# Tighter slot schedule for the edge-placement pieces, with the room checks queued into free slots

A Trainium2 kernel in Tile, reviewed for correctness before it was run.

## The reference

~~~python
import numpy as np
import jax
import jax.numpy as jnp
def _softmax(x, axis=-1):
    return jax.nn.softmax(x, axis=axis)
def _gelu(x):
    return jax.nn.gelu(x, approximate=True)
def _silu(x):
    return jax.nn.silu(x)
def _sigmoid(x):
    return jax.nn.sigmoid(x)
def _layernorm(x, axis=-1, eps=1e-05):
    m = jnp.mean(x, axis=axis, keepdims=True)
    v = jnp.var(x, axis=axis, keepdims=True)
    return (x - m) / jnp.sqrt(v + eps)
def _scatter_add(tgt, idx, src, axis=0):
    return tgt.at[idx].add(src)
def _segment_sum(src, seg, n):
    return jax.ops.segment_sum(src, seg, n)
kernel_name = 'mk_gnn_resnorm_d1_gnn_r8_3df9fb'
def setup_inputs(seed: int=0):
    np.random.seed(seed)
    _w = jnp.asarray
    def _rec_inputs():
        import jax
        import jax.numpy as jnp
        _gk = jax.random.key(seed)
        x = -0.0006008 + 1.001 * jax.random.normal(jax.random.fold_in(_gk, 1), (6250, 128), jnp.float32)
        src = jax.random.randint(jax.random.fold_in(_gk, 2), (100000,), 0, 6250, jnp.int32)
        dst = jax.random.randint(jax.random.fold_in(_gk, 3), (100000,), 0, 6250, jnp.int32)
        _o = jnp.argsort(dst, stable=True)
        src = src[_o]
        dst = dst[_o]
        edge_attr_128 = 0.000167468 + 1.0002 * jax.random.normal(jax.random.fold_in(_gk, 11), (100000, 128), jnp.float32)
        return (x, src, dst, edge_attr_128)
    x, src, dst, edge_attr_128 = _rec_inputs()
    def _L0_gnn_setup():
        import jax, jax.numpy as jnp
        import numpy as np
        N_NODES = 2500
        N_EDGES = 40000
        D = 128
        LN_EPS = 1e-05
        key = jax.random.key(seed)
        k1, k2, k3, k4 = jax.random.split(key, 4)
        x = jax.random.normal(k1, (N_NODES, D), dtype=jnp.float32)
        edge_index = jax.random.randint(k2, (2, N_EDGES), 0, N_NODES, dtype=jnp.int64)
        edge_attr = jax.random.normal(k3, (N_EDGES, D), dtype=jnp.float32)
        W = jax.random.normal(k4, (3 * D, D), dtype=jnp.float32) / np.sqrt(3 * D)
        b = jnp.zeros((D,), dtype=jnp.float32)
        gamma = jnp.ones((D,), dtype=jnp.float32)
        beta = jnp.zeros((D,), dtype=jnp.float32)
        return {'x': x, 'edge_index': edge_index, 'edge_attr': edge_attr, 'W': W, 'b': b, 'gamma': gamma, 'beta': beta}
    _L0_gnn_all = _L0_gnn_setup()
    _L0_gnn_in = {k: v for k, v in _L0_gnn_all.items() if k in ('W', 'b', 'gamma', 'beta')}
    del _L0_gnn_all
    return {'x': x, 'src': src, 'dst': dst, 'edge_attr_128': edge_attr_128, 'L0_gnn_W': _L0_gnn_in['W'], 'L0_gnn_b': _L0_gnn_in['b'], 'L0_gnn_gamma': _L0_gnn_in['gamma'], 'L0_gnn_beta': _L0_gnn_in['beta']}
def reference(x, src, dst, edge_attr_128, L0_gnn_W, L0_gnn_b, L0_gnn_gamma, L0_gnn_beta):
    import jax
    import jax.numpy as jnp
    def _L0_gnn_ref(x, edge_index, edge_attr, W, b, gamma, beta):
        import jax, jax.numpy as jnp
        import numpy as np
        N_NODES = 2500
        N_EDGES = 40000
        D = 128
        LN_EPS = 1e-05
        row, col = (edge_index[0], edge_index[1])
        msg_in = jnp.concatenate([x[row], x[col], edge_attr], axis=-1)
        h = msg_in @ W + b
        mu = jnp.mean(h, axis=-1, keepdims=True)
        var = jnp.mean(jnp.square(h - mu), axis=-1, keepdims=True)
        h = (h - mu) * jax.lax.rsqrt(var + LN_EPS) * gamma + beta
        msg = jax.nn.relu(h)
        out = jax.ops.segment_sum(msg, row, num_segments=x.shape[0])
        return out
    edge_index = jnp.stack([src, dst])
    x = _layernorm(x + _L0_gnn_ref(x, edge_index, edge_attr_128, L0_gnn_W, L0_gnn_b, L0_gnn_gamma, L0_gnn_beta), axis=-1)
    return x
_drawn_inputs = setup_inputs
def setup_inputs(seed=0):
    import zlib
    import numpy as np
    out = dict(_drawn_inputs(seed))
    spreads = {'L0_gnn_b': (0.0, 0.1), 'L0_gnn_gamma': (1.0, 0.2), 'L0_gnn_beta': (0.0, 0.1)}
    factors = {}
    for name, (base, spread) in spreads.items():
        noise = np.random.default_rng([zlib.crc32(name.encode()), seed]).standard_normal(out[name].shape)
        drawn = base * np.exp(spread * noise) if base else spread * noise
        out[name] = jnp.asarray(drawn.astype(out[name].dtype))
    for name, factor in factors.items():
        out[name] = (out[name] * factor).astype(out[name].dtype)
    return out
~~~

## The kernel before

This version passed the check below.

Parts that the change does not touch are left out, as marked.

~~~python
from contextlib import ExitStack
import concourse.bass as bass
import concourse.tile as tile
from concourse import mybir
from concourse._compat import with_exitstack
from concourse.masks import make_identity
F32 = mybir.dt.float32
BF16 = mybir.dt.bfloat16
F16 = mybir.dt.float16
I32 = mybir.dt.int32
AF = mybir.ActivationFunctionType
ALU = mybir.AluOpType
AX = mybir.AxisListType
P = 128
D = 128
LN_EPS = 1e-5
N = 6250
E = 100000
TILES = 782
LAST = E - (TILES - 1) * P
NB, BN = 50, 125
RUN = 8
NPAD = 6400
PT = 4
WN = 42
TABLES = [(0, 128), (0, 512), (0, 1536), (0, NPAD)]
PIECES = 196
TABLE_FROM = [0, 3, 13, 45, PIECES]
HALF = PIECES // 2
BANKS = {"hp": 2, "sel": 3, "tr": 1}
SPLITS = [(168, 4, 320, [12, 24, 44, 44, 44]),
          (168, 4, 320, [42, 42, 42, 42]),
          (168, 4, 320, [42, 42, 42, 42]),
          (120, 3, 192, [40, 40, 40]),
          (80, 2, 128, [40, 40]),
          (78, 2, 128, [39, 39])]
EARLY = 19
TMAX = 44
BY_PE = 4
FN = 2
LAST_Y = 6
PG = 7
PG_AT = 192
XG = 4
ROW = 132
ACW = 130
MAGIC = 12582912.0
BIG = 1.0e4
def first_tiles():
    out = [0]
    for n, _, _, _ in SPLITS:
        out.append(out[-1] + n)
    assert out[-1] == TILES
    return out
def dram_ap(t, offset, ap):
    return bass.AP(tensor=t.tensor, offset=t.offset + offset, ap=ap)
def col_bc(t, n):
    return t.unsqueeze(2).to_broadcast([t.shape[0], t.shape[1], n])
def row_bc(t, n):
    return t.unsqueeze(1).to_broadcast([t.shape[0], n, t.shape[1]])
def flat(t):
    return t.rearrange("p t d -> p (t d)")
def fast_path(ctx, tc, io, bad_d):
    nc = tc.nc
    first_tile = first_tiles()
    const = ctx.enter_context(tc.tile_pool(name="const", bufs=1))
    dram = ctx.enter_context(tc.tile_pool(name="dram", bufs=1, space=bass.MemoryType.DRAM))
    psum = ctx.enter_context(tc.tile_pool(name="psum", bufs=1, space=bass.MemoryType.PSUM))
    xb_d = [dram.tile([3, hi - lo, D], BF16, name=f"xb_d{k}") for k, (lo, hi) in enumerate(TABLES)]
    written = mybir.DependencyInfo(mybir.DependencyClass.Sync, mybir.DependencyReason.DATA)
    done = []
    def pe(i, cost=1):
        done.append((i.ins, cost))
        return i
    drel_d = dram.tile([PIECES, PT * P], BF16, name="drel_d")
    sorted_d = [dram.tile([NB * k * P + 2 * (n - k) * P, ROW], F32, name=f"sorted{s}")
                for s, (n, k, _, _) in enumerate(SPLITS)]
    tabs = ctx.enter_context(tc.tile_pool(name="tabs", bufs=1))
    place_pool = ctx.enter_context(tc.tile_pool(name="place", bufs=1))
    edge = ctx.enter_context(tc.tile_pool(name="edge", bufs=2))
    early = ExitStack()
    setup = early.enter_context(tc.tile_pool(name="setup", bufs=1))
    proj_pool = early.enter_context(tc.tile_pool(name="proj", bufs=2))
    xT_of = {}
    def load_x(g, k, queue=nc.sync):
        xT = proj_pool.tile([P, XG * P], F32, name="xT", bufs=3)
        n = min(XG * P, (NPAD, TABLES[2][1])[k] - g * XG * P)
        queue.dma_start(xT[:, :n], io[("xT", "xN")[k]][:, g * XG * P:g * XG * P + n])
        xT_of[g, k] = xT
    n0 = SPLITS[0][3][0]
    b_bc = const.tile([P, D], F32, name="b_bc")
    gamma_row = const.tile([1, D], F32, name="gamma_row")
    gamma_bc = const.tile([P, D], F32, name="gamma_bc")
    beta_bc = const.tile([P, D], F32, name="beta_bc")
    w3 = const.tile([P, 3, D], F32, name="w3")
    w_in = io["W"].rearrange("(k p) d -> p k d", p=P)
    src_i = setup.tile([P, TILES], I32, name="src_i")
    dst_i = setup.tile([HALF, 2, PT * P], I32, name="dst_i")
    base_i = setup.tile([1, PIECES], I32, name="base_i")
    eps = const.tile([P, 1], F32, name="eps")
    nc.vector.memset(eps, LN_EPS)
    order = ExitStack()
    order.enter_context(tc.manual_schedule(engines={
        mybir.EngineType.Activation, mybir.EngineType.SP}))
    nc.scalar.dma_start(w3[:, 1, :], w_in[:, 1, :])
    nc.sync.dma_start(gamma_row, dram_ap(io["gamma"], 0, [[0, 1], [1, D]]))
    load_x(0, 1, nc.scalar)
    nc.sync.dma_start(src_i[:, :8 * n0], io["srcT"][:, :8 * n0])
    nc.scalar.dma_start(w3[:, 2, :], w_in[:, 2, :])
    nc.sync.dma_start(dst_i, io["dstC"])
    nc.scalar.dma_start(base_i, io["base"])
    warm = const.tile([P, 1], F32, name="warm")
    nc.scalar.activation(warm, eps, AF.Sqrt)
    order.close()
    def late_loads():
        nc.scalar.dma_start(w3[:, 0, :], w_in[:, 0, :])
        for t, v in ((b_bc, io["b"]), (beta_bc, io["beta"]), (gamma_bc, io["gamma"])):
            nc.scalar.dma_start(t, dram_ap(v, 0, [[0, P], [1, D]]))
    iota_i = const.tile([P, P], I32, name="iota_i")
    nc.gpsimd.iota(iota_i, pattern=[[1, P]], base=0, channel_multiplier=0)
    part_i = const.tile([P, 1], I32, name="part_i")
    nc.gpsimd.iota(part_i, pattern=[[1, 1]], base=0, channel_multiplier=1)
    ident = const.tile([P, P], F32, name="ident")
    make_identity(nc, ident)
    row_i = setup.tile([2, P], I32, name="row_i")
    nc.gpsimd.iota(row_i, pattern=[[0, P]], base=0, channel_multiplier=1)
    second_row = const.tile([2, P], BF16, name="second_row")
    nc.gpsimd.tensor_copy(second_row, row_i)
    ones_h = const.tile([P, P], BF16, name="ones_h")
    nc.vector.memset(ones_h, 1.0)
    iota_row = const.tile([P, P], F32, name="iota_row")
    beside_t = psum.tile([P, 512], F32, name="beside")
    beside, counts = beside_t[:, :PG_AT], beside_t[:, PG_AT:]
    beta_p = beside_t[:, 512 - P:]
    iota_p, zero_p, at = beside[:, 0:P], beside[:, P:P + 1], beside[:, P + 8:P + 8 + NB]
    part = const.tile([P, 1], F32, name="part")
    before = const.tile([P, P], BF16, name="before")
    ident_h = const.tile([P, P], BF16, name="ident_h")
    ident_f16 = const.tile([P, P], F16, name="ident_f16")
    part_w = const.tile([P, 1], F32, name="part_w")
    over_w = const.tile([P, 2], F32, name="over_w")
    def constants():
        nc.vector.tensor_copy(iota_p, iota_i)
        nc.vector.tensor_copy(iota_row, iota_i)
        nc.vector.tensor_copy(part, part_i)
        nc.vector.memset(zero_p, 0.0)
        nc.vector.tensor_scalar(before, iota_row, part, None, op0=ALU.is_gt)
        for i in range(2):
            nc.gpsimd.tensor_scalar(over_w[:, i:i + 1], part, (i + 1) * WN - 0.5, float(WN),
                                    op0=ALU.is_gt, op1=ALU.mult)
        nc.gpsimd.tensor_tensor(part_w, part, over_w[:, 0:1], op=ALU.subtract)
        nc.gpsimd.tensor_tensor(part_w, part_w, over_w[:, 1:2], op=ALU.subtract)
        nc.gpsimd.tensor_copy(ident_h, ident)
        nc.gpsimd.tensor_copy(ident_f16, ident)
    empty = const.tile([P, RUN, ROW], F32, name="empty")
    nc.gpsimd.memset(empty, 0.0)
    nc.gpsimd.memset(empty[:, :, D:D + 1], 200.0)
    def clear(s, p0, n, queue):
        _, k, f, _ = SPLITS[s]
        parts = 2 * (k * P - f) // RUN
        return queue.dma_start(
            dram_ap(sorted_d[s], 2 * (p0 * k * P + f) * ROW,
                    [[RUN * ROW, parts], [2 * k * P * ROW, n], [1, RUN * ROW]]),
            row_bc(flat(empty[:parts, :, :]), n))
    sgn = const.tile([P, D], F32, name="sgn")
    wsum = const.tile([P, 4], F32, name="wsum")
    wmean = const.tile([P, 4], F32, name="wmean")
    w = const.tile([P, 3, D], F32, name="w")
    bias = const.tile([P, D], F32, name="bias")
    sgn_row = const.tile([1, D], F32, name="sgn_row")
    sgn_h = const.tile([1, D], BF16, name="sgn_h")
    def signs():
        nc.vector.tensor_scalar(sgn_row, gamma_row, 0.0, 2.0, op0=ALU.is_ge, op1=ALU.mult)
        nc.vector.tensor_scalar(sgn_h, sgn_row, -1.0, None, op0=ALU.add)
        spread = psum.tile([P, PT, P], F32, name="hp", bufs=2)
# ... lines 176 to 194 left out
    bkt = const.tile([P, TILES], F32, name="bkt")
    bkt_h = const.tile([P, TILES], BF16, name="bkt_h")
    sloc = const.tile([P, TILES], F32, name="sloc")
    src_f = setup.tile([P, TILES], F32, name="src_f")
# ... lines 199 to 224 left out
    bad = const.tile([P, 5], F32, name="bad")
    nc.vector.memset(bad, 0.0)
    ones_f = const.tile([P, 1], F32, name="ones_f")
    nc.vector.memset(ones_f, 1.0)
    dst_f = setup.tile([HALF, 2, PT * P], F32, name="dst_f")
    drel = setup.tile([HALF, 2, PT * P], BF16, name="drel")
    first_f = setup.tile([HALF, 2], F32, name="first_f")
# ... lines 232 to 240 left out
    def check_windows():
        nc.vector.tensor_copy(flat(dst_f), flat(dst_i))
        ends = setup.tile([HALF, 2, 2], F32, name="ends")
# ... lines 244 to 253 left out
    base_f = setup.tile([1, PIECES], F32, name="base_f")
    base_t = setup.tile([1, PIECES], F32, name="base_t")
    base_c = const.tile([1, PIECES], I32, name="base_c")
# ... lines 257 to 269 left out
    xa = tabs.tile([P, NB, 3 * D], BF16, name="xa")
    acc = tabs.tile([P, NB, ACW], F32, name="acc")
    n_proj = [-(-NB // XG), TABLES[2][1] // (XG * P)]
    n_banks = 0
    def project(g, k):
# ... lines 275 to 280 left out
        ps = psum.tile([P, XG, P], F32, name=name, bufs=BANKS[name])
# ... lines 282 to 290 left out
        else:
            xb_t = proj_pool.tile([P, 3, XG, D], BF16, name="xb", bufs=4)
# ... lines 293 to 316 left out
    room = [const.tile([P, NB], F32, name=f"room{s}") for s in range(len(SPLITS))]
    place_i = const.tile([P, TILES], I32, name="place_i")
    for r in room:
        nc.vector.memset(r, -1.0)
    def places(s, t0, T):
        oh = place_pool.tile([P, NB, TMAX], BF16, name="oh")
        sc = place_pool.tile([P, NB, TMAX], BF16, name="sc")
        far = place_pool.tile([P, NB, TMAX], F16, name="far")
# ... lines 325 to 339 left out
        end = place_pool.tile([P, NB + 1], F32, name="end")
        nc.vector.memset(end[:, 0:1], 0.0)
        nc.vector.tensor_copy(end[:, 1:], sc_v[:, :, T - 1])
        cnt = place_pool.tile([P, NB], BF16, name="cnt")
# ... lines 344 to 361 left out
        pos_t = place_pool.tile([P, TMAX], F32, name="pos")
# ... lines 363 to 378 left out
    def check_early():
        n = place_pool.tile([P, NB], F32, name="n_edges")
        nc.vector.tensor_scalar(n, room[0], SPLITS[0][2] - 0.5, None, op0=ALU.is_gt)
        nc.vector.tensor_reduce(bad[:, 4:5], n.unsqueeze(1), axis=AX.X, op=ALU.max)
    def check_room(s):
        for s, r in [(s, room[s])]:
            _, k, f, _ = SPLITS[s]
            n = place_pool.tile([P, NB], F32, name="n_edges")
            nc.vector.tensor_scalar(n, r, 1.0, None, op0=ALU.add)
            lo = place_pool.tile([P, NB], F32, name="lo")
            nc.vector.tensor_scalar(lo, n, float(f), None, op0=ALU.is_lt)
            nc.vector.scalar_tensor_tensor(lo, n, float(k * P), lo, op0=ALU.is_gt, op1=ALU.add)
            red = place_pool.tile([P, 1], F32, name="red")
            nc.vector.tensor_reduce(red, lo.unsqueeze(1), axis=AX.X, op=ALU.max)
            nc.vector.tensor_tensor(bad[:, 2:3], bad[:, 2:3], red, op=ALU.add)
    def all_checks():
        nc.tensor.matmul(counts[0:1, 0:5], ones_f, bad, start=True, stop=True)
        bad_n = const.tile([1, 1], F32, name="bad_n")
        nc.vector.tensor_reduce(bad_n, counts[0:1, 0:5].unsqueeze(1), axis=AX.X, op=ALU.add)
        nc.vector.tensor_copy(bad_d, bad_n)
    HS, DG = 8, 2
    hs_all = [const.tile([P, PT, ROW], F32, name=f"hs{i}") for i in range(HS)]
# ... lines 401 to 403 left out
    def edge_loads(q):
# ... lines 405 to 408 left out
        eT = edge.tile([P, DG * PT * P], F32, name="eT", bufs=3)
        db = edge.tile([P, DG * PT * P], BF16, name="db", bufs=3)
# ... lines 411 to 425 left out
    def edge_window(q):
# ... lines 427 to 432 left out
        win = edge.tile([P, D], BF16, name="win", bufs=6)
# ... lines 434 to 436 left out
    def edge_spread(q):
        row = q // 2
        db = psum.tile([P, PT * P], F32, name="sel", bufs=BANKS["sel"])
        nc.tensor.matmul(db, (ones_h[0:1, :], second_row)[row], drel[0:row + 1, q % 2, :],
                         start=True, stop=True)
        near = setup.tile([P, PT * P], BF16, name="near", bufs=2)
        nc.scalar.copy(near, db)
        held["db", q] = near
    def edge_hot(q):
# ... lines 446 to 452 left out
        oh = edge.tile([P, PT * P], BF16, name="ohd", bufs=3)
        nc.vector.tensor_scalar(oh[:, :m * P], db, part_w, None, op0=ALU.is_equal)
        held["oh", q] = oh
    def features(q):
# ... lines 457 to 459 left out
        hp = psum.tile([P, PT, P], F32, name="hp", bufs=2)
# ... lines 461 to 486 left out
    TIE = (12, 196)
    waiting = []
    def scatters(n, tied):
        total, seen, at = sum(c for _, c in done), 0, []
        for i, c in done:
            seen += c
            while len(at) < n and seen * n >= (len(at) + 1) * total:
                at.append(i)
        done.clear()
        for k, (s, q, j) in enumerate(waiting[:n]):
# ... lines 497 to 504 left out
            if tied:
                tc.add_manual_dep(i.ins, at[k].name, written, reason="rows behind products")
# ... lines 507 to 513 left out
    def open_late():
        early.close()
        late["blk"] = ctx.enter_context(tc.tile_pool(name="blk", bufs=2))
        late["fin"] = ctx.enter_context(tc.tile_pool(name="fin", bufs=2))
        late["msg"] = [late["blk"].tile([P, KMAX, ACW], F32, name=f"msg{i}", bufs=1)
# ... lines 519 to 521 left out
        for _ in range(BANKS["sel"]):
            sel = psum.tile([P, PT, P], F32, name="sel", bufs=BANKS["sel"])
            nc.tensor.matmul(flat(sel), ones_h, row_bc(ones_h, PT), start=True, stop=True)
    KMAX = 2 * max(k for _, k, _, _ in SPLITS)
    MS = 2
    cut = const.tile([P, D], F32, name="cut")
    g2 = const.tile([P, D], F32, name="g2")
    beta2 = const.tile([P, D], F32, name="beta2")
# ... lines 530 to 541 left out
    def load_pair(s, p):
        k = 2 * SPLITS[s][1]
        pair = late["blk"].tile([P, KMAX, ROW], F32, name="hl", bufs=4)
# ... lines 545 to 547 left out
    class Pair:
# ... lines 549 to 554 left out
        def ones(self):
            blk, k = late["blk"], self.k
            self.hl = loaded.pop((self.s, self.p))
            self.ohe = blk.tile([P, KMAX, P], F32, name="ohe", bufs=4)
# ... lines 559 to 561 left out
        def turn(self, name="tr"):
            self.ohn = late["blk"].tile([P, KMAX, P], BF16, name="ohn", bufs=2)
            half = self.ohe.bitcast(BF16)
            for j0, m in [(0, self.k)]:
                tr = psum.tile([P, PT, P], F32, name=name, bufs=BANKS[name]).bitcast(BF16)
# ... lines 567 to 572 left out
        def seed(self, g, copy=nc.scalar.copy, name="sel"):
            j0, m = self.groups[g]
            self.sel[g] = psum.tile([P, PT, P], F32, name=name, bufs=BANKS[name])
            copy(self.sel[g][:, :m, :], self.hl[:, j0:j0 + m, 0:D])
        def seed_by_pe(self, g):
            j0, m = self.groups[g]
            name = "hp" if (g + self.p * len(self.groups)) % 2 else "sel"
            sel = psum.tile([P, PT, P], F32, name=name, bufs=BANKS[name])
# ... lines 581 to 594 left out
        def square(self, g):
            blk, m = late["blk"], self.groups[g][1]
            ss = blk.tile([P, PT], F32, name="ss", bufs=4)
            sq = blk.tile([P, PT, P], F32, name="sq")
# ... lines 599 to 601 left out
            std = blk.tile([P, PT], F32, name="std", bufs=4)
            nc.scalar.activation(std[:, :m], ss[:, :m], AF.Sqrt, bias=eps, scale=1.0 / D)
            self.std[g] = std
        def root(self, g):
            m = self.groups[g][1]
            self.rstd[g] = late["blk"].tile([P, PT], F32, name="rstd", bufs=4)
            nc.vector.reciprocal(self.rstd[g][:, :m], self.std[g][:, :m])
        def scale(self, g):
            j0, m = self.groups[g]
            rstd = self.rstd[g]
            last = self.s == n_split - 1
            for j in sorted(range(m), key=lambda j: j % 2 if last else 0):
                nc.vector.scalar_tensor_tensor(self.msg[:, j0 + j, 0:D], self.sel[g][:, j, :],
                                               rstd[:, j:j + 1], cut, op0=ALU.mult, op1=ALU.max)
        def sums(self):
            k = self.k
            pa_t = psum.tile([P, 512], F32, name="pa")
# ... lines 619 to 623 left out
        def betas(self, y):
            new = psum.tile([P, PT, P], F32, name="sel", bufs=BANKS["sel"])
# ... lines 626 to 639 left out
    class Finish:
        def __init__(self, b0, n):
            self.b0, self.n, self.total = b0, n, None
        def load(self):
            self.xs = late["fin"].tile([P, FN, D], F32, name="xs", bufs=5)
# ... lines 645 to 650 left out
        def result(self):
            if self.b0 < NB - LAST_Y:
                self.y = late["fin"].tile([P, FN, D], F32, name="y", bufs=5)
                return
            if "last_y" not in late:
                late["last_y"] = late["fin"].tile([P, LAST_Y, D], F32, name="last_y", bufs=1)
            at = self.b0 - (NB - LAST_Y)
            self.y = late["last_y"][:, at:at + self.n, :]
        def counts(self, n):
            for j in range(self.n):
                nc.vector.scalar_tensor_tensor(self.y[:, j, :], beta_p, n[:, j, :],
                                               self.y[:, j, :], op0=ALU.mult, op1=ALU.add)
        def last_sums(self, j, pa, new):
            if j == 0:
                self.total = late["fin"].tile([P, FN], F32, name="total", bufs=4)
                self.part = late["fin"].tile([P, FN, D], F32, name="part", bufs=1)
            nc.vector.tensor_tensor(self.part[:, j, :], pa[:, j, 0:D], g2, op=ALU.mult)
            nc.vector.scalar_tensor_tensor(self.y[:, j, :], new[:, j, :], 1.0,
                                           self.part[:, j, :], op0=ALU.mult, op1=ALU.add,
                                           accum_out=self.total[:, j:j + 1])
        def stats_block(self, j):
            y = self.y
            if self.total is None:
                self.total = late["fin"].tile([P, FN], F32, name="total", bufs=4)
            nc.vector.scalar_tensor_tensor(y[:, j, :], beta_p, acc[:, self.b0 + j, D:D + 1],
                                           y[:, j, :], op0=ALU.mult, op1=ALU.add,
                                           accum_out=self.total[:, j:j + 1])
        def stats(self):
            for j in range(self.n):
                self.stats_block(j)
        def squares(self, var):
            fsq = late["fin"].tile([P, FN, D], F32, name="fsq")
            for j in range(self.n):
                nc.scalar.activation(fsq[:, j, :], self.y[:, j, :], AF.Square, scale=-float(D),
                                     bias=self.total[:, j:j + 1], accum_out=var[:, j:j + 1])
        def root(self):
            fin = late["fin"]
            var = fin.tile([P, FN], F32, name="var")
            self.squares(var)
            self.std = fin.tile([P, FN], F32, name="fstd", bufs=3)
            nc.scalar.activation(self.std, var, AF.Sqrt, bias=eps, scale=1.0 / D ** 3)
        def norm(self):
            fin = late["fin"]
            self.rstd = fin.tile([P, FN], F32, name="frstd", bufs=3)
            nc.vector.reciprocal(self.rstd, self.std)
        def moved(self):
            fin = late["fin"]
            self.shift = fin.tile([P, FN], F32, name="shift", bufs=3)
            nc.vector.scalar_tensor_tensor(self.shift, self.total, -1.0 / D, self.rstd,
                                           op0=ALU.mult, op1=ALU.mult)
        def end_block(self, j, engine):
            y = self.y
            if engine is nc.scalar:
                nc.scalar.activation(y[:, j, :], y[:, j, :], AF.Identity,
                                     bias=self.shift[:, j:j + 1], scale=self.rstd[:, j:j + 1])
            else:
                engine.tensor_scalar(y[:, j, :], y[:, j, :], self.rstd[:, j:j + 1],
                                     self.shift[:, j:j + 1], op0=ALU.mult, op1=ALU.add)
        def end(self, engine, queue):
            for j in range(self.n):
                self.end_block(j, engine)
            queue.dma_start(io["out"][:, self.b0 * D:(self.b0 + self.n) * D], flat(self.y))
    n_split = len(SPLITS)
    def run(g, n=1):
        for _ in range(n):
            next(g, None)
    n_step = 8
    pieces = []
    for s in range(n_split):
        t = first_tile[s]
        for T in SPLITS[s][3]:
            pieces.append((t / PT, places(s, t, T), T, s))
            t += T
        assert t == first_tile[s + 1]
    order = ExitStack()
    order.enter_context(tc.manual_schedule(engines={
        mybir.EngineType.PE, mybir.EngineType.DVE, mybir.EngineType.Activation,
        mybir.EngineType.SP}))
    tr = psum.tile([P, PT, P], F32, name="tr", bufs=BANKS["tr"])
    def turning(n):
        for _ in range(n):
            nc.tensor.matmul(flat(tr), ones_h, row_bc(ones_h, PT), start=True, stop=True)
    turning(6)
    constants()
    spread = signs()
    turning(3)
    weights(1, 2, spread)
    groups = [project(0, 1)]
    first, second = pieces[0][1], pieces[1][1]
    run(groups[0])
    turning(10)
    edge_loads(0)
    load_x(1, 1)
    load_x(2, 1)
    windows(0)
    source_nodes(0, n0)
    run(groups[0])
    run(first)
    run(groups[0], 2)
    edge_weights()
    windows(1)
    windows(2)
    edge_spread(0)
    edge_spread(1)
    bases([0])
    for q in range(3):
        edge_base(q)
    run(groups[0], 2)
    for q in range(3):
        edge_window(q)
    edge_loads(2)
    run(groups[0])
    keep_windows()
    run(first, 3)
    features(0)
    source_pairs(0, n0)
    run(first, 2)
    edge_hot(0)
    run(first, 2)
    edge_hot(1)
    bases([1])
    source_blocks(n0, 8 * n0)
    todo = [(g, 1) for g in range(1, n_proj[1])]
    todo += [(g, k) for g in range(n_proj[0]) for k in (2, 0)]
    loads = {2 * g + n_proj[1] - 4: (g, 0) for g in range(1, n_proj[0])}
    n_todo = len(todo)
    others = {0: lambda: (late_loads(), load_x(0, 0), nc.sync.dma_start(
                  src_i[:, 8 * n0:], io["srcT"][:, 8 * n0:])), 1: lambda: bases(range(2, len(TABLES))),
              8: lambda: source_blocks(8 * n0, first_tile[1]),
              25: lambda: source_nodes(first_tile[1], TILES // 2),
              27: lambda: source_pairs(first_tile[1], TILES // 2),
              40: lambda: source_nodes(TILES // 2, TILES),
              42: lambda: source_pairs(TILES // 2, TILES),
              2: lambda: weights(0, 1), 3: biases, 10: check_early, 36: check_windows,
              37: check_bases, 38: cuts, 44: lambda: open_late()}
    steps_at = {}
    free = 9
    for n, (want, g, T, s) in enumerate(pieces):
        if n == 0:
            continue
        if n == 1:
            at_slots = [0, 0, 0, 2, 2, 2, 2, 2]
        elif n == 2:
            at_slots = [2, 3, 4, 5, 5, 6, 6, 7, 7, 8, 8]
        else:
            at_slots = [int(free + i * T / 42) for i in (0, 1, 2, 3, 4, 4, 5, 6, 7, 8, 9)]
            free += T / 42 * 10
        assert at_slots[-1] < want
        for x in at_slots:
            steps_at.setdefault(x, []).append(g)
        if n + 1 == len(pieces) or pieces[n + 1][3] != s:
            others[at_slots[-1] + 1] = lambda s=s: check_room(s)
    others[at_slots[-1] + 3] = all_checks
    pairs = [(s, p) for s in range(n_split - 1) for p in range(NB // 2)]
    at_work = {}
    n_steps = 0
    def second(step):
        return lambda x: step(x) if len(x.groups) > 1 else None
    def only(step):
        return lambda x: step(x) if len(x.groups) == 1 else None
    FLOW = [(14, lambda x: x.add()), (11, second(lambda x: (x.root(1), x.scale(1)))),
            (9, lambda x: (x.root(0), x.scale(0))), (13, lambda x: x.sums()),
            (8, second(lambda x: x.pick(1))), (6, lambda x: x.pick(0)),
            (7, second(lambda x: x.seed(1))), (5, second(lambda x: x.seed(0))),
            (3, only(lambda x: x.seed(0))),
            (3, only(lambda x: x.turned())),
            (9, second(lambda x: x.square(1))), (7, lambda x: x.square(0)),
            (4, second(lambda x: x.turned())), (2, second(lambda x: x.turn())),
            (1, only(lambda x: x.turn())),
            (0, lambda x: x.ones()),
            (-6, None)]
    def work(n):
        nonlocal n_steps
        for _ in range(n):
            for off, step in FLOW:
                i = n_steps - LEAD - off
                if i % 4 or not 0 <= i // 4 < len(pairs):
                    continue
                if step is None:
                    load_pair(*pairs[i // 4])
                    continue
                if off == 0:
                    at_work[i // 4] = Pair(*pairs[i // 4])
                step(at_work[i // 4])
            n_steps += 1
    LEAD, ENDQ, ENDS = 6, 1, 0
    LAG = 5
    due = [(first_tile[s] // PT + LAG, (s - 1) * 2 * NB) for s in range(1, n_split)]
    due.append((-(-TILES // PT) + ENDQ, len(pairs) * 4 + ENDS))
    def steps_due(q):
        for (q0, n0), (q1, n1) in zip(due, due[1:]):
            if q0 <= q < q1:
                return n0 + (n1 - n0) * (q - q0) // (q1 - q0)
        return 0
    cleared = {s: 0 for s in range(n_split)}
    def clear_pairs(s, n):
        for p0 in range(cleared[s], min(cleared[s] + n, NB // 2)):
            i = clear(s, p0, 1, nc.sync)
            if s == 0:
                tc.declare_no_dep(i.ins, group="early", reason="see check_early")
                tc.add_to_no_dep_group("clear", i.ins)
            cleared[s] = p0 + 1
    ahead = 3
    for s, (n_tiles, _, _, _) in enumerate(SPLITS):
        p0, p1 = first_tile[s] // PT, -(-first_tile[s + 1] // PT)
        slots = p1 - p0
        for i in range(slots):
            q = p0 + i
            for g in groups:
                run(g)
            while ahead <= min(q + 4, 3 + q + q // 3):
                edge_loads(ahead)
                edge_window(ahead)
                ahead += 1
            if s + 1 < n_split and i >= slots - (30 if s else 26):
                clear_pairs(s + 1, 1 if slots > NB // 2 else 2)
            if q not in (0, 2):
                edge_hot(q + 2)
            if q != 3:
                edges(s, q)
            n = steps_due(q + 1) - n_steps
            work(min(n, 1))
            if q != 3:
                evict(s, q)
            if q == 0:
                edge_hot(2)
            if not TIE[0] <= q < TIE[1]:
                scatters(len(waiting), False)
            for g in steps_at.pop(q, []):
                run(g)
                if q == 2 and ("oh", 3) in held:
                    edges(s, 3)
                    evict(s, 3)
            if q == 2:
                edge_hot(4)
            work(n - 1)
            if TIE[0] < q < TIE[1]:
                scatters(len(waiting) - PT, True)
            if s == 0:
                if todo and q > 1 and (q % 4 or q == 4):
                    groups = groups[-5:] + [project(*todo.pop(0))]
                    run(groups[-1])
                    if n_todo - len(todo) in loads:
                        load_x(*loads.pop(n_todo - len(todo)))
                clear_pairs(0, 1 + i % 2 if 1 <= i else 0)
            if q in others:
                others.pop(q)()
        if s == 0:
            assert not todo and not loads
    s, n = n_split - 1, NB // 2
    x = [Pair(s, p) for p in range(n)]
    f = [Finish(2 * p, 2) for p in range(n)]
    def at(p):
        return 0 <= p < n
    assert x[0].groups == [(0, PT)]
    squares = {}
    def squares_of(i):
        if i not in squares:
            squares[i] = late["blk"].tile([P, PT + FN], F32, name="ss6", bufs=4)
        return squares[i]
    def roots(i):
        ss = squares_of(i)
        sq = late["blk"].tile([P, PT, P], F32, name="sq")
        for j in range(PT):
            nc.scalar.activation(sq[:, j, :], x[i].sel[0][:, j, :], AF.Square, scale=float(D),
                                 accum_out=ss[:, j:j + 1])
        c = PT + FN if at(i - 4) else PT
        std = late["blk"].tile([P, PT + FN], F32, name="std6", bufs=4)
        nc.scalar.activation(std[:, :c], ss[:, :c], AF.Sqrt, bias=eps, scale=1.0 / D ** 3)
        x[i].std[0] = std
    def head():
        for p in range(2):
            x[p].ones()
        f[n - 1].load()
        work(1)
        x[0].seed(0)
        x[0].turn()
        x[0].turned()
        x[1].turn("hp")
        x[1].turned()
        x[1].seed(0, nc.vector.tensor_copy, "hp")
        f[0].load()
# ... lines 933 to 937 left out
    both = {name: late["fin"].tile([P, 2 * FN], F32, name=name + "4", bufs=1)
# ... lines 939 to 941 left out
    def tail(i):
# ... lines 943 to 979 left out
        rstd = late["blk"].tile([P, PT + FN], F32, name="rstd6", bufs=4)
# ... lines 981 to 1002 left out
    work(max(4 * len(pairs) - n_steps, 2))
    while waiting:
        scatters(1, True)
        work(2)
# ... lines 1007 to 1009 left out
    def warm(n, behind=False):
        if not spare_bank:
            spare_bank.append(psum.tile([P, PT, P], F32, name="tr", bufs=BANKS["tr"]))
        for i in range(n):
            w = nc.tensor.matmul(flat(spare_bank[0]), ones_h, row_bc(ones_h, PT), start=True,
                                 stop=True)
            if behind and i == 0:
                tc.add_manual_dep(w.ins, last_scatter[0], written, reason="keeps PE at work")
    nc.vector.tensor_copy(beta_p, beta2)
    while n_steps < n_last - 5:
        work(1)
        warm(1)
# ... lines 1022 to 1025 left out
    head()
    assert not steps_at and not others and all(cleared[s] == NB // 2 for s in cleared)
    for i in range(n):
        tail(i)
# ... lines 1030 to 1058 left out
def gnn_resnorm_kernel(ctx, tc, io):
    nc = tc.nc
    keep = ctx.enter_context(tc.tile_pool(name="keep", bufs=1))
    bad_t = keep.tile([1, 1], I32, name="bad_t")
# ... lines 1063 to 1067 left out
G_CHUNK = 16
G_GROUP = 4
G_NODES = 8
def general_path(ctx, tc, io):
# ... lines 1072 to 1075 left out
    const = ctx.enter_context(tc.tile_pool(name="g_const", bufs=1))
    dram = ctx.enter_context(tc.tile_pool(name="g_dram", bufs=1, space=bass.MemoryType.DRAM))
    psum = ctx.enter_context(tc.tile_pool(name="g_psum", bufs=2, space=bass.MemoryType.PSUM))
    xa_d = dram.tile([N, D], F32, name="g_xa_d")
    xb_d = dram.tile([N, D], F32, name="g_xb_d")
    tables = [dram.tile([n_rows, D], F32, name=f"g_acc{k}") for k in range(G_GROUP)]
# ... lines 1082 to 1084 left out
    x_sb = const.tile([P, NB, D], F32, name="g_x_sb")
    nc.sync.dma_start(flat(x_sb), io["xblk"])
    ident = const.tile([P, P], F32, name="g_ident")
    make_identity(nc, ident)
    wn = const.tile([P, 2, D], F32, name="g_wn")
    nc.scalar.dma_start(wn, io["W"][0:2 * D, :].rearrange("(k p) d -> p k d", p=P))
    we = const.tile([P, D], F32, name="g_we")
    nc.scalar.dma_start(we, io["W"][2 * D:3 * D, :])
    b_bc = const.tile([P, D], F32, name="g_b_bc")
    gamma_bc = const.tile([P, D], F32, name="g_gamma_bc")
    beta_bc = const.tile([P, D], F32, name="g_beta_bc")
    for t, v in ((b_bc, io["b"]), (gamma_bc, io["gamma"]), (beta_bc, io["beta"])):
        nc.scalar.dma_start(t, dram_ap(v, 0, [[0, P], [1, D]]))
    eps = const.tile([P, 1], F32, name="g_eps")
    nc.vector.memset(eps, LN_EPS)
    kmm = const.tile([P, P], I32, name="g_kmm")
    nc.gpsimd.iota(kmm, pattern=[[-1, P]], base=0, channel_multiplier=1)
    before = const.tile([P, P], F32, name="g_before")
    nc.vector.tensor_scalar(before, kmm, 0.0, None, op0=ALU.is_ge)
    spare_i = const.tile([P, 1], I32, name="g_spare_i")
    nc.gpsimd.iota(spare_i, pattern=[[1, 1]], base=N, channel_multiplier=1)
    spare = const.tile([P, 1], F32, name="g_spare")
    nc.vector.tensor_copy(spare, spare_i)
    with tc.tile_pool(name="g_node", bufs=2) as node:
        zero = node.tile([P, zrows * D], F32, name="g_zero", bufs=1)
# ... lines 1110 to 1112 left out
        for b0, n in groups:
            xa = node.tile([P, G_NODES, D], F32, name="g_xa")
            xb = node.tile([P, G_NODES, D], F32, name="g_xb")
            for j in range(n):
                pt = psum.tile([P, G_GROUP, D], F32, name="g_pt")
                nc.tensor.transpose(pt[:, 0, :BN], x_sb[:BN, b0 + j, :], ident[:BN, :BN])
                xT = node.tile([P, D], F32, name="g_xT")
                nc.scalar.copy(xT[:, :BN], pt[:, 0, :BN])
                ph = psum.tile([P, G_GROUP, D], F32, name="g_ph")
# ... lines 1122 to 1127 left out
    e0 = 0
    while e0 < E:
        n = min(G_CHUNK, (E - e0) // P)
        parts = P if n else E - e0
        chunks.append((e0, parts, max(n, 1)))
        e0 += parts * max(n, 1)
    def rows_ap(t, row0, parts, per_part, row):
        return dram_ap(t, row0 * row, [[per_part * row, parts], [1, per_part * row]])
    with tc.tile_pool(name="g_load", bufs=2) as load, tc.tile_pool(name="g_work", bufs=2) as work:
        for e0, parts, n in chunks:
            et = load.tile([P, G_CHUNK, D], F32, name="g_et")
            nc.sync.dma_start(flat(et[:parts, :n, :]), rows_ap(ea, e0, parts, n, D))
            si = load.tile([P, G_CHUNK], I32, name="g_si")
            nc.sync.dma_start(si[:parts, :n], rows_ap(src, e0, parts, n, 1))
            di = load.tile([P, G_CHUNK], I32, name="g_di")
            nc.sync.dma_start(di[:parts, :n], rows_ap(dst, e0, parts, n, 1))
            srow = load.tile([P, P * G_CHUNK], I32, name="g_srow")
# ... lines 1145 to 1147 left out
            sf = load.tile([P, G_CHUNK], F32, name="g_sf")
            nc.vector.tensor_copy(sf[:parts, :n], si[:parts, :n])
            soff = load.tile([P, G_CHUNK], F32, name="g_soff")
            nc.vector.tensor_scalar(soff[:parts, :n], sf[:parts, :n], spare[:parts], None,
                                    op0=ALU.subtract)
            for j0 in range(0, n, G_GROUP):
                m = min(G_GROUP, n - j0)
                ga = work.tile([P, G_GROUP, D], F32, name="g_ga")
                gb = work.tile([P, G_GROUP, D], F32, name="g_gb")
# ... lines 1157 to 1163 left out
                same = work.tile([P, G_GROUP, P], F32, name="g_same")
                count = work.tile([P, G_GROUP], F32, name="g_count")
# ... lines 1166 to 1171 left out
                first = work.tile([P, G_GROUP], F32, name="g_first")
# ... lines 1173 to 1176 left out
                idx = work.tile([P, G_GROUP], I32, name="g_idx")
                nc.vector.tensor_scalar(idx[:parts, :m], first[:parts, :m], spare[:parts], None,
                                        op0=ALU.add)
                pt = psum.tile([P, G_GROUP, D], F32, name="g_pt")
# ... lines 1181 to 1183 left out
                eT = work.tile([P, G_GROUP, P], F32, name="g_eT")
                nc.scalar.copy(eT[:, :m, :parts], pt[:, :m, :parts])
                ph = psum.tile([P, G_GROUP, D], F32, name="g_ph")
# ... lines 1187 to 1193 left out
                st = work.tile([P, G_GROUP, 6], F32, name="g_st")
                mv = work.tile([P, G_GROUP, 2], F32, name="g_mv")
# ... lines 1196 to 1198 left out
                std = work.tile([P, G_GROUP], F32, name="g_std")
                nc.scalar.activation(std[:parts, :m], mv[:parts, :m, 1], AF.Sqrt, bias=eps[:parts])
                rstd = work.tile([P, G_GROUP], F32, name="g_rstd")
                nc.vector.reciprocal(rstd[:parts, :m], std[:parts, :m])
                z = work.tile([P, G_GROUP, D], F32, name="g_z")
# ... lines 1204 to 1212 left out
                msg = work.tile([P, G_GROUP, D], F32, name="g_msg")
                nc.scalar.activation(msg[:parts, :m, :], z[:parts, :m, :], AF.Relu)
                pm = psum.tile([P, G_GROUP, D], F32, name="g_pm")
# ... lines 1216 to 1218 left out
                sums = work.tile([P, G_GROUP, D], F32, name="g_sums")
# ... lines 1220 to 1226 left out
    with tc.tile_pool(name="g_fin", bufs=2) as fin:
        for b0, n in groups:
            accs = []
            for k, t in enumerate(tables):
                a = fin.tile([P, G_NODES, D], F32, name=f"g_a{k}")
                (nc.sync, nc.scalar)[k % 2].dma_start(a[:BN, :n, :], by_block(t, b0, n))
                accs.append(a[:BN, :n, :])
            a0 = accs[0]
            for a in accs[1:] + [x_sb[:BN, b0:b0 + n, :]]:
                nc.vector.tensor_tensor(a0, a0, a, op=ALU.add)
            st = fin.tile([P, G_NODES, 6], F32, name="g_fst")
            mv = fin.tile([P, G_NODES, 2], F32, name="g_fmv")
# ... lines 1239 to 1241 left out
            std = fin.tile([P, G_NODES], F32, name="g_fstd")
            nc.scalar.activation(std[:BN, :n], mv[:BN, :n, 1], AF.Sqrt, bias=eps[:BN])
            rstd = fin.tile([P, G_NODES], F32, name="g_frstd")
            nc.vector.reciprocal(rstd[:BN, :n], std[:BN, :n])
            y = fin.tile([P, G_NODES, D], F32, name="g_y")
# ... lines 1247 to 1250 left out
def kernel(**inputs):
# ... lines 1252 to 1278 left out
    io = {k[3:]: nc.dram_tensor(k, v.shape, mybir.dt.from_np(v.dtype), kind="ExternalInput").ap()
          for k, v in arrays.items()}
    io["out"] = nc.dram_tensor("out", (P, NB * D), F32, kind="ExternalOutput").ap()
# ... lines 1282 to 1286 left out
~~~

## The change

The placement generators that compute where each edge row lands in the sorted DRAM buffers are spread over the slots of the main loop. The change introduces `PLACE_SLOTS = 7`, so a 42-tile piece from the fourth piece on takes seven slots instead of ten and the placements finish well ahead of the edges that use them. The room checks and the final check move with the pieces. They are collected in `checks` and put into the first free entry of `others`, so that none overwrites another scheduled job.

~~~diff
--- before.py
+++ after.py
@@ -35,8 +35,9 @@
           (80, 2, 128, [40, 40]),
           (78, 2, 128, [39, 39])]
 EARLY = 19
 TMAX = 44
+PLACE_SLOTS = 7
 BY_PE = 4
 FN = 2
 LAST_Y = 6
 PG = 7
@@ -783,8 +784,9 @@
               42: lambda: source_pairs(TILES // 2, TILES),
               2: lambda: weights(0, 1), 3: biases, 10: check_early, 36: check_windows,
               37: check_bases, 38: cuts, 44: lambda: open_late()}
     steps_at = {}
+    checks = []
     free = 9
     for n, (want, g, T, s) in enumerate(pieces):
         if n == 0:
             continue
@@ -792,16 +794,21 @@
             at_slots = [0, 0, 0, 2, 2, 2, 2, 2]
         elif n == 2:
             at_slots = [2, 3, 4, 5, 5, 6, 6, 7, 7, 8, 8]
         else:
-            at_slots = [int(free + i * T / 42) for i in (0, 1, 2, 3, 4, 4, 5, 6, 7, 8, 9)]
-            free += T / 42 * 10
+            each = T / 42 * PLACE_SLOTS
+            at_slots = [int(free + i * each / 10) for i in (0, 1, 2, 3, 4, 4, 5, 6, 7, 8, 9)]
+            free += each
         assert at_slots[-1] < want
         for x in at_slots:
             steps_at.setdefault(x, []).append(g)
         if n + 1 == len(pieces) or pieces[n + 1][3] != s:
-            others[at_slots[-1] + 1] = lambda s=s: check_room(s)
-    others[at_slots[-1] + 3] = all_checks
+            checks.append((at_slots[-1] + 1, lambda s=s: check_room(s)))
+    checks.append((at_slots[-1] + 3, all_checks))
+    for q, f in checks:
+        while q in others:
+            q += 1
+        others[q] = f
     pairs = [(s, p) for s in range(n_split - 1) for p in range(NB // 2)]
     at_work = {}
     n_steps = 0
     def second(step):
~~~

## The check

The check is the build for the chip, then a run in the instruction-level simulator with its race detector on. The run must end, and the outputs must be finite and agree with the reference within bounds. The ways it can end:

A. it passes
B. a data race: two accesses to the same memory (SBUF, PSUM or DRAM) that nothing orders, a PSUM bank conflict among them
C. a semaphore race: a wait that different increments can meet, or an increment or clear that is not ordered with a wait and can change what the wait sees
D. deadlock or hang: instructions wait on each other for ever, whether the build finds the cycle, the simulator stops, or the run times out
E. NaN or inf turns up in an output or on the way
F. wrong values: finite, but they differ from the reference by more than the check allows
G. a read of memory that was never written or still holds another tile's data, or an access out of bounds
H. the build refuses the kernel: no space, an operand or instruction that the hardware rules do not allow, or a check of the builder such as low-precision accumulation
I. the chip stops the program with an error

## The review, before the run

The change moves instructions in program order only. The question is therefore which producers the pieces relied on being ahead of, since a read issued before its write gets no dependency on that write.

**New slots.** `each = T / 42 * PLACE_SLOTS`, starting at `free = 9`.
- Piece 3 (T=44, tiles 80–123): each = 7.33, slots 9–15.
- Piece 4 (tiles 124–167): start 16.33, slots 16–22.
- Piece 5 (split 1, tiles 168–209): start 23.67, slots 23, 24, 25, 25, 26, 26, 27, 27, 28, 29, 29.
- Later pieces start near 30, 37, 44, 51, 58 and so on; the last step is at slot 125.

Before the change, piece 5 started at int(29.95) = 29.

**Producers of the source tables (least trust).** `bkt`, `bkt_h` and `sloc` are `[P, TILES]` const tiles filled by column range. These entries of `others` did not move:
- slot 8: `source_blocks(8 * n0, first_tile[1])`, tiles 96–167.
- slot 25: `source_nodes(first_tile[1], TILES // 2)`, tiles 168–390.
- slot 27: `source_pairs(first_tile[1], TILES // 2)`.
- slots 40 and 42: the same for tiles 391–781.

Pieces 3 and 4 need tiles up to 167, ready at slot 8, so they are safe. Piece 10 (tiles 378–419) now starts at 58, after 42, so it is safe.

Piece 5 is not. Its first steps fall at 23 and 24, and two more at 25. In the slot body, `for g in steps_at.pop(q, [])` stands before `if q in others`, so the slot-25 steps also precede `source_nodes`. Four placement steps are issued before columns 168–209 have a writer.

The body of `places` is partly hidden, but the prologue shows what its early steps need. `source_nodes(0, n0)` is followed by `run(first)` and `run(first, 3)`, and only then by `source_pairs(0, n0)`. The first four steps thus appear to consume the node tables, most likely the one-hot `oh` built from `bkt_h`.

DVE order is fixed by `manual_schedule`, so no reordering puts the write first. The tile already owns its slot through columns 0–167, so the build has no reason to object. The later write is ordered behind the read, which makes this neither a race nor a cycle. Those columns in `const` simply hold never-written bytes, NaN in the simulator.

**Could the fallback rescue it?** If the comparison turned NaN into zeros, piece 5 would add no counts. `check_room(1)` would probably flag blocks below 320 and request the general path. By then split 1 would have misplaced rows and unwritten rows below `f`, which `clear` does not cover, and `load_pair` would read them. That is again an unwritten read or a NaN.

**Assertion `at_slots[-1] < want`.** Finishing earlier only loosens it; piece 5 has 29 < 42.

**Collisions in `others`.** The checks land at 23, 51, 79, about 100, 113, 126 and 128. None meets an existing key, and each is at least one slot after its split's last step. `all_checks` follows every `check_room`.

**place_pool reuse.** `oh`, `sc` and `far` have one buffer. Consecutive pieces do not interleave. Where two share a slot (pieces 15 and 16 near 99), the list runs the older one first.

**check_early at 10.** It now follows three steps of piece 3 instead of two. The room update should be later in the generator, and a wrong count there would only select the fallback.

**open_late at 44.** It closes `setup` after the last source job at 42. `bkt`, `sloc` and `place_i` live in `const`, so this is safe.

**Scatters.** Places are issued earlier than before relative to the scatters that use them. PSUM tags and shapes are unchanged.

The remaining doubt is how the simulator reports the read: as unwritten memory or as a NaN.

A 7%, B 3%, C 1%, D 3%, E 25%, F 5%, G 53%, H 2%, I 1%

Forecast: G.

## The result

The version read memory that it had not written, or went out of bounds.

~~~text
RuntimeError: Attempt to read data for sbuf tensor bkt_h_150 (id: 40) accessed memory that's uninitialized
~~~

## The repair

A later version passed the same check. Against the failing version:

~~~diff
--- before.py
+++ after.py
@@ -772,20 +772,20 @@
     bases([1])
     source_blocks(n0, 8 * n0)
     todo = [(g, 1) for g in range(1, n_proj[1])]
     todo += [(g, k) for g in range(n_proj[0]) for k in (2, 0)]
     loads = {2 * g + n_proj[1] - 4: (g, 0) for g in range(1, n_proj[0])}
     n_todo = len(todo)
     others = {0: lambda: (late_loads(), load_x(0, 0), nc.sync.dma_start(
                   src_i[:, 8 * n0:], io["srcT"][:, 8 * n0:])), 1: lambda: bases(range(2, len(TABLES))),
               8: lambda: source_blocks(8 * n0, first_tile[1]),
-              25: lambda: source_nodes(first_tile[1], TILES // 2),
-              27: lambda: source_pairs(first_tile[1], TILES // 2),
+              18: lambda: source_nodes(first_tile[1], TILES // 2),
+              20: lambda: source_pairs(first_tile[1], TILES // 2),
               40: lambda: source_nodes(TILES // 2, TILES),
               42: lambda: source_pairs(TILES // 2, TILES),
               2: lambda: weights(0, 1), 3: biases, 10: check_early, 36: check_windows,
               37: check_bases, 38: cuts, 44: lambda: open_late()}
     steps_at = {}
     checks = []
     free = 9
     for n, (want, g, T, s) in enumerate(pieces):
         if n == 0:
~~~

## Why

**Cause.** The change gives each placement piece from the fourth on fewer slots. With `each = T / 42 * PLACE_SLOTS`, the pieces after the fourth start earlier. The jobs that fill the source tables kept their fixed slots in `others`:

`25: lambda: source_nodes(first_tile[1], TILES // 2),`
`27: lambda: source_pairs(first_tile[1], TILES // 2),`

`bkt_h` is one tile, `const.tile([P, TILES], BF16, name="bkt_h")`, filled by column range. `first_tile[1]` is 168, because split 0 holds 168 tiles. The two jobs above are the ones that take columns 168 to 390.

**Counting.** Numbering the pieces from 0, pieces 0 to 4 belong to split 0 (12, 24, 44, 44, 44 tiles). Piece 5 is the first of split 1 and covers tiles 168 to 209.

- Before the change, `free` went 9, 19.48, 29.95, so piece 5 had its first step in slot 29, after both jobs.
- After the change, `free` goes 9, 16.33, 23.67. Piece 5 has its steps in slots 23, 24, 25, 25, 26, 26, 27, 27, 28, 29, 29.

Within a slot, `for g in steps_at.pop(q, []):` runs before `if q in others:`. So the steps of slots 23 and 24 and both of slot 25 are issued before `source_nodes`. Those of 26 and 27 are issued before `source_pairs`.

A read issued before its write gets no dependency on that write; the later write is instead ordered behind the read. There is therefore no race and no cycle. The read meets columns that nothing has written, and the simulator stops with `Attempt to read data for sbuf tensor bkt_h_150 (id: 40) accessed memory that's uninitialized`. Earlier pieces are safe: their tiles end at 167, and `source_blocks(8 * n0, first_tile[1])` runs in slot 8, before piece 3 starts in slot 9.

**Repair.** It moves `source_nodes` to slot 18 and `source_pairs` to slot 20. Both are now issued before slot 23, so piece 5 reads written columns. The raw `src_i[:, 8 * n0:]`, from which they appear to start (their bodies are left out), is loaded by the job in slot 0, so the earlier place should have its input. Keys 18 and 20 were free in `others`, and the first check lands in slot 23. This cures the order; it does not hide the read, and the later version passed the whole check, values included.

`PLACE_SLOTS = 7` and the `checks` list are unchanged in the repair, so the tighter schedule and the queued checks can stand. The jobs in slots 40 and 42 also stay. The first piece that needs tiles from 391 on is piece 10 (tiles 378 to 419), which starts in slot 58.

**Not settled.** The bodies of `places`, `source_nodes` and `source_pairs` are largely left out. The message names neither the column nor the step, so which step of piece 5 read first is not pinned. It is also open whether moving `source_nodes` alone would pass (not run). The steps in 26 and 27 make it likely that `source_pairs` had to move too, if those steps read what it writes.

## On a chip

Yes, probably: the read is issued ahead of the write, so the chip would take whatever bytes those columns of `bkt_h` held, and the later write would not repair what had been computed from them. Piece 5 could then place its edges wrongly; `check_room` might or might not flag that. This rests on the code's order alone; no chip run is shown.

## The review in hindsight

The review was right in both letter and cause. The deciding step was to recompute `free` for the piece that crosses `first_tile[1]` and set it against the unmoved jobs: "Its first steps fall at 23 and 24, and two more at 25." It then settled the tie in slot 25 by the order of two lines in the loop body, where the steps stand before `if q in others`.

It also used the prologue to infer what the hidden steps read: `source_nodes(0, n0)` comes before `run(first)`, while `source_pairs(0, n0)` comes only after four steps. From this it named `bkt_h`, the tile in the message.

One argument went further than the code allows. "DVE order is fixed by `manual_schedule`" takes the reader and the writer to be on that engine, which the visible lines do not show. The conclusion did not need it, because a read issued first has no earlier write to wait for, and the later write is ordered behind the read, on any engine.

## What to carry to other kernels

When a change moves consumers earlier in a hand-made schedule, list every producer that sits at a fixed slot and recompute, for each consumer, its first slot against the producer of its own column range. Inside one slot, let the order of the lines in the loop body decide ties. A tile filled in column ranges deserves this check most, because its early columns are valid and an unwritten late range is easily missed in reading; here automatic dependencies could not help, since the read was issued before the write.
